# A change to a kernel

A Trainium2 kernel in raw Bass. Each change is traced through the code before it is run; then its result is given, and at the end why.

## The inputs

From the reference program:

~~~python
kernel_name = 'mk_xattn_seq_d2_seqx_r8_e36e69'
~~~

The reference program's inputs, by name, type and shape:

~~~text
x: float32 [64, 128, 128]
ctx_1024: float32 [64, 77, 128]
mask_Bx1xSxS2_fk0: float32 [64, 1, 128, 77]
L0_xattn_Wq: float32 [128, 128]
L0_xattn_bq: float32 [128]
L0_xattn_Wk: float32 [128, 128]
L0_xattn_bk: float32 [128]
L0_xattn_Wv: float32 [128, 128]
L0_xattn_bv: float32 [128]
L0_xattn_Wo: float32 [128, 128]
L0_xattn_bo: float32 [128]
L0_xattn_gamma: float32 [128]
L0_xattn_beta: float32 [128]
L1_xattn_attn_norm_w: float32 [128]
L1_xattn_to_qkv_w: float32 [128, 3072]
L1_xattn_to_out_w: float32 [1024, 128]
L1_xattn_persist_mem: float32 [16, 16, 64]
L1_xattn_mem_pool_norm_w: float32 [128]
L1_xattn_to_mem_tokens_w: float32 [128, 128]
L1_xattn_ff_norm_w: float32 [128]
L1_xattn_ff_w1: float32 [128, 682]
L1_xattn_ff_b1: float32 [682]
L1_xattn_ff_w2: float32 [341, 128]
L1_xattn_ff_b2: float32 [128]
~~~

## The kernel

This version passes the check below. Parts that the changes do not touch are left out, as marked.

~~~python
from contextlib import ExitStack
from functools import partial
import numpy as np
import concourse.bass as bass
from concourse import mybir
ALU = mybir.AluOpType
ACT = mybir.ActivationFunctionType
F32 = mybir.dt.float32
BF16 = mybir.dt.bfloat16
F32R = mybir.dt.float32r
AX_X = mybir.AxisListType.X
B, S, D = 64, 128, 128
S2 = 77
H = 16
HD0 = D // H
GROUP = 4
DH = 64
INNER = H * DH
PAIRS = H // 2
SEG = 64
NSEG = S // SEG
NPM, NM = 16, 16
PRE = 1 + NPM
VROW = HD0 + 1
KEYS = SEG + PRE
VW = DH + 1
DFF = 341
FCH = 3
FROWS = [128, 128, DFF - 256]
LN_EPS, RMS_EPS = 1e-5, 1.1920929e-07
CLAMP = 50.0
BANK = 512
NEG = -1e30
CHUNKS = 4
QK = ("q0", "k0", "q1", "k1")
def banks(ctx, nc, psum, stage, first_bank, n_banks, tasks, same_bank=()):
    names = [t[0] for t in tasks]
    steps_on = [n > 0 and name not in same_bank for n, name in enumerate(names)]
    place = [sum(steps_on[:n + 1]) % n_banks for n in range(len(names))]
    fills = [ctx.enter_context(nc.semaphore(f"{stage}_bank{first_bank + n}_filled")) for n in range(n_banks)]
    def in_bank_of(task):
        n = names.index(task)
        users = [m for m in range(len(names)) if place[m] == place[n]]
        return users, users.index(n)
    def at(task):
        return psum[:, first_bank + place[names.index(task)], :]
    def fill(task):
        return fills[place[names.index(task)]]
    def is_filled(task, seq):
        users, position = in_bank_of(task)
        return fill(task), seq * len(users) + (position + 1)
    def is_free(task, seq):
        users, position = in_bank_of(task)
        _, read, k, per_seq = tasks[users[position - 1]]
        if position > 0:
            return read, seq * per_seq + k
        return read, 0 if first(seq) else seq * per_seq + (k - per_seq)
    return at, fill, is_filled, is_free
def steps(semaphore, *names):
    return semaphore, lambda name, seq: seq * len(names) + (names.index(name) + 1)
def wait(eng, signal_count):
    signal, count = signal_count
    if not (isinstance(count, int) and count <= 0):
        eng.wait_ge(signal, count)
def passed(eng, signal):
    eng.sem_inc(signal, 1)
def first(seq):
    return isinstance(seq, int) and seq == 0
def build(nc, seq_pack, mask_t, ctx_in, cross_pack, cols_pack, rows_pack, to_qkv_w, to_out_w, persist_mem, to_mem_tokens_w, ff_w1, ff_w2,
          c_rope, c_tables, c_select, out):
    with ExitStack() as ctx:
        def sb(name, shape, dt=F32):
            return ctx.enter_context(nc.sbuf_tensor(name, shape, dt))
        def sem(name):
            return ctx.enter_context(nc.semaphore(name))
        psum = ctx.enter_context(nc.psum_tensor("psum", [128, 8, BANK], F32))
        memv_dram = nc.dram_tensor("memv_dram", (B, INNER), F32, kind="Internal").ap()
        cross_w = sb("cross_w", [128, 5 * D + GROUP])
        wq, wk, wv, wo, ident = (cross_w[:, D * n:D * (n + 1)] for n in range(5))
        wqkv = sb("wqkv", [D, 3 * INNER])
        wqkv_hi, wqkv_lo = (sb(n, [D, 3 * INNER], F32R) for n in ("wqkv_hi", "wqkv_lo"))
        wout = sb("wout", [128, PAIRS, D])
        wmem = sb("wmem", [D, D])
        w1 = sb("w1", [D, 2 * DFF])
        w2 = sb("w2", [128, FCH, D])
        cols = sb("cols", [128, 6 + 2 * FCH])
        BQ, BK, BV, NW, PW, FW = range(6)
        ff_bias = cols[:, 6:].rearrange("p (a c) -> p a c", a=2)
        half_bg = sb("half_bg", [128, FCH])
        rows = sb("rows", [128, 4, D])
        bo_rep, ga_rep, be_rep, b2_rep = (rows[:, n, :] for n in range(4))
        ident_b = sb("ident_b", [128, 128], BF16)
        rope = sb("rope", [128, 2, DH])
        headmask = cross_w[:, 5 * D:]
        causal_b = sb("causal_b", [128, SEG], BF16)
        select_b = sb("select_b", [128, H, KEYS], BF16)
        shift_b = sb("shift_b", [128, S], BF16)
        seq_in = sb("seq_in", [128, S + S2 + D])
        xT, ctxT, x_sb = seq_in[:, 0:S], seq_in[:, S:S + S2], seq_in[:, S + S2:]
        maskT = sb("maskT", [S2, S])
        wT = sb("wT", [S2, S])
        xb = sb("xb", [S, D])
        q0T = sb("q0T", [D, S])
        k0T = sb("k0T", [D, S2])
        kmask = sb("kmask", [D, GROUP, S2])
        v0 = sb("v0", [S2, H, VROW])
        z0 = sb("z0", [S2, H, S])
        rden0 = sb("rden0", [S, H])
        c0 = sb("c0", [S, D])
        c0T = sb("c0T", [D, S])
        r0 = sb("r0", [S, D])
# ... lines 112 to 142 left out
        HALF = (S2 + 1) // 2
# ... lines 144 to 163 left out
        zeros_set = sem("zeros_set")
# ... lines 165 to 167 left out
        setup_pe, setup_act, setup_dve, setup_pool = sem("setup_pe"), sem("setup_act"), sem("setup_dve"), sem("setup_pool")
        memv_stored = sem("memv_stored")
        dve_passed, pool_passed, sp_passed = sem("dve_passed"), sem("pool_passed"), sem("sp_passed")
        inputs_in = sem("inputs_in")
        wT_ready = sem("wT_ready")
        xb_ready = sem("xb_ready")
        k0_ready = sem("k0_ready")
        qkv0_ready = sem("qkv0_ready")
        kmask_ready = sem("kmask_ready")
        z_ready = sem("z_ready")
        clip_ready = sem("clip_ready")
        exp0_ready = sem("exp0_ready")
        c0_ready = sem("c0_ready")
        c0T_ready = sem("c0T_ready")
        var0_ready, rstd0_ready = sem("var0_ready"), sem("rstd0_ready")
# ... lines 183 to 211 left out
        sT_ready = sem("sT_ready")
        tanh_step = sem("tanh_step")
        silu_ready = sem("silu_ready")
        out_ready = sem("out_ready")
        out_stored = sem("out_stored")
        cross_at, cross_fill, cross_filled, cross_free = banks(ctx, nc, psum, "cross", 0, 2, [
            ("qkv", qkv0_ready, 1, 1), *[(f"score{t}", z_ready, t + 1, 4) for t in range(4)],
            ("pv", c0_ready, 1, 1), ("c0T", c0T_ready, 1, 1), ("wo", r_ready, 1, 1)])
        self_at, self_fill, self_filled, self_free = banks(ctx, nc, psum, "self", 2, 4, [
            ("xnT", xnT_lo_ready, 1, 1), ("q0", rope_ready, 1, 4), ("k0", rope_ready, 2, 4), ("v0", v_ready, 1, 2),
            ("q1", rope_ready, 3, 4), ("k1", rope_ready, 4, 4),
            *[(f"{name}T", q_ready if name[0] == "q" else k_ready, int(name[1]) + 1, 2) for name in QK],
            ("v1", v_ready, 2, 2),
# ... lines 225 to 241 left out
        CROSS_WEIGHTS_IN, WEIGHTS_IN = 16 * len(cross_loads), 16 * len(weight_loads)
        chunk = [slice(HALF * k // CHUNKS, HALF * (k + 1) // CHUNKS) for k in range(CHUNKS)]
        def columns(name):
            lo = INNER * (name[0] == "k") + BANK * int(name[1])
            return slice(lo, lo + BANK)
        block = ctx.enter_context(nc.Block())
        def pipeline(eng, body, rest_of_setup=lambda: None):
            body(0, None, None)
            rest_of_setup()
            body(1, 0, None)
            body(2, 1, 0)
            with eng.Fori(1, B - 2) as i:
                body(i + 2, i + 1, i)
            body(None, B - 1, B - 2)
            body(None, None, B - 1)
        @block.sync
        def _(sp):
            for dst, src in cross_loads:
                sp.dma_start(dst, src).then_inc(cross_w_in, 16)
            def rest_of_setup():
                sp.dma_start(wqkv[:], to_qkv_w).then_inc(wqkv_in, 16)
                for k, tokens in enumerate(chunk):
                    for half in range(2):
                        n = min(tokens.stop, S2 - HALF * half) - tokens.start
                        lo = HALF * half + tokens.start
                        sp.dma_start(ctx_all[B * half:B * (half + 1), tokens.start:tokens.start + n, :],
                                     ctx_in[:, lo:lo + n, :]).then_inc(ctx_all_in[k], 16)
                for dst, src in weight_loads:
                    sp.dma_start(dst, src).then_inc(w_in, 16)
                sp.wait_ge(zeros_set, 3)
                for s in range(NSEG):
                    sp.dma_start(vall[s][SEG + 1:KEYS, 0:H * VW].rearrange("n (h w) -> n h w", h=H)[:, :, 0:DH],
                                 persist_mem.rearrange("h n d -> n h d")).then_inc(pm_v_in, 16)
            def store(f):
                sp.wait_ge(out_ready, f + 1)
                passed(sp, sp_passed)
                sp.dma_start(out[bass.ds(f, 1), :, :].rearrange("b s d -> (b s) d"), out_sb[:]).then_inc(out_stored, 16)
            def body(c, a, f):
                if c is not None:
                    if not first(c):
                        wait(sp, cross_filled("qkv", c - 1))
                        passed(sp, sp_passed)
                    wait(sp, (xb_ready, c))
                    passed(sp, sp_passed)
                    wait(sp, (wT_ready, c))
                    passed(sp, sp_passed)
                    sp.dma_start(seq_in[:], seq_pack[bass.ds(c, 1), :, :].rearrange("b p n -> (b p) n")).then_inc(inputs_in, 16)
                    sp.dma_start(maskT[:], mask_t[bass.ds(c, 1), :, :].rearrange("b k s -> (b k) s")).then_inc(inputs_in, 16)
                if a is not None:
                    if first(a):
                        sp.wait_ge(setup_act, 4)
                        sp.dma_start(memv_dram, memv[:]).then_inc(memv_stored, 16)
                        sp.wait_ge(memv_stored, 16)
                    else:
                        wait(sp, self_filled("pv3", a - 1))
                        passed(sp, sp_passed)
                    for s in range(NSEG):
                        sp.dma_start(vall[s][SEG:SEG + 1, 0:H * VW].rearrange("n (h w) -> n h w", h=H)[:, :, 0:DH],
                                     memv_dram[bass.ds(a, 1), :].rearrange("b (h d) -> b h d", h=H)).then_inc(memv_in, 16)
                if f is not None and not first(f):
                    store(f - 1)
            pipeline(sp, body, rest_of_setup)
            store(B - 1)
            sp.wait_ge(out_stored, 16 * B)
        @block.gpsimd
        def _(pool):
            nc.gpsimd.memset(nhalf[:], -0.5).then_inc(nhalf_set, 1)
            for t in (*vall, half_gate, tanh_gate):
                nc.gpsimd.memset(t[:], 0.0).then_inc(zeros_step, 1)
            nc.gpsimd.memset(v0[:], 1.0).then_inc(zeros_set, 1)
            pool.wait_ge(zeros_step, 4)
            for s in range(NSEG):
                nc.gpsimd.memset(vall[s][:, 0:H * VW].rearrange("n (h w) -> n h w", h=H)[:, :, DH:VW], 1.0).then_inc(zeros_step, 1)
            pool.wait_ge(zeros_step, 6)
            for s in range(NSEG):
                mem_col = vall[s][SEG:SEG + 1, 0:H * VW].rearrange("n (h w) -> n h w", h=H)[:, :, DH:VW]
                nc.gpsimd.memset(mem_col, float(NM)).then_inc(zeros_set, 1)
            pool.wait_ge(setup_dve, 1)
            def body(c, a, f):
                def rotated(name):
                    pool.wait_ge(rope_ready, a * 4 + (QK.index(name) + 1))
                    sl = columns(name)
                    nc.gpsimd.tensor_tensor(ra[:, sl], ra[:, sl], rb[:, sl], ALU.add).then_inc(rot_ready, 1)
                def clamped(t):
                    lim = CLAMP * float(HD0) ** 0.5
                    zt = z0[:, 4 * t:4 * t + 4, :]
                    pool.wait_ge(z_ready, c * 4 + (t + 1))
                    passed(pool, pool_passed)
                    nc.gpsimd.tensor_scalar(zt, zt, lim, -lim, ALU.min, ALU.max).then_inc(clip_ready, 1)
                if c is not None:
                    pool.wait_ge(k0_ready, c + 1)
                    nc.gpsimd.tensor_tensor(kmask[:], headmask.unsqueeze(2).broadcast_to([D, GROUP, S2]),
                                            k0T[:].unsqueeze(1).broadcast_to([D, GROUP, S2]), ALU.mult).then_inc(kmask_ready, 1)
                if f is not None:
                    pool.wait_ge(ms1_ready, f + 1)
                    nc.gpsimd.tensor_tensor(st1[:, 2:3], st1[:, 0:1], nhalf[:], ALU.pow).then_inc(rms1_ready, 1)
                if a is not None:
                    if first(a):
                        pool.wait_ge(setup_dve, 4)
                        nc.gpsimd.tensor_tensor(pool_st[:, 1:2], pool_st[:, 0:1], nhalf[0:B, :], ALU.pow).then_inc(setup_pool, 1)
                    for name in QK:
                        rotated(name)
# ... lines 344 to 346 left out
                if a is not None:
                    if first(a):
                        pool.wait_ge(setup_act, 3)
                    else:
                        wait(pool, self_filled("score3", a - 1))
                    mk = memk[:, bass.ds(a, 1), :].rearrange("p b c -> p c b").unsqueeze(2).broadcast_to([128, PAIRS, NSEG, 1])
                    nc.gpsimd.tensor_copy(kall[:, :, :, SEG:SEG + 1], mk).then_inc(memk_ready, 1)
                if f is not None:
                    pool.wait_ge(gate_ready, f + 1)
                    wait(pool, (sT_ready, f))
                    nc.gpsimd.tensor_tensor(ug[:], tanh_gate[:], half_gate[:], ALU.mult).then_inc(tanh_step, 1)
                    pool.wait_ge(tanh_step, f + 1)
                    nc.gpsimd.tensor_tensor(ug[:], ug[:], half_gate[:], ALU.add).then_inc(silu_ready, 1)
                if c is not None:
                    pool.wait_ge(inputs_in, c * 32 + 32)
                    wait(pool, (xn_ready, c))
                    nc.gpsimd.tensor_tensor(xb[:], x_sb[:], bo_rep[:], ALU.add).then_inc(xb_ready, 1)
                    if first(c):
                        pool.wait_ge(wqkv_hi_ready, 1)
                        nc.gpsimd.tensor_tensor(wqkv_lo[:], wqkv[:], wqkv_hi[:].bitcast(F32), ALU.subtract).then_inc(wqkv_lo_ready, 1)
                if a is not None:
                    pool.wait_ge(xn_ready, a + 1)
                    wait(pool, (x1_ready, a))
                    passed(pool, pool_passed)
                    nc.gpsimd.tensor_scalar(y_keep[:], y[:], 1.0, 0.0, ALU.mult, ALU.add).then_inc(ykeep_ready, 1)
                if f is not None:
                    pool.wait_ge(x1_ready, f + 1)
                    wait(pool, (out_ready, f))
                    nc.gpsimd.tensor_tensor(x1b[:], x1[:], b2_rep[:], ALU.add).then_inc(x1b_ready, 1)
                if c is not None:
                    pool.wait_ge(var0_ready, c + 1)
                    nc.gpsimd.tensor_tensor(st0[:, 3:4], st0[:, 2:3], nhalf[:], ALU.pow).then_inc(rstd0_ready, 1)
                    pool.wait_ge(ms0_ready, c + 1)
                    nc.gpsimd.tensor_tensor(st0[:, 6:7], st0[:, 4:5], nhalf[:], ALU.pow).then_inc(rms0_ready, 1)
            pipeline(pool, body)
        @block.scalar
        def _(act):
            copy = lambda out, in_, **k: nc.scalar.activation(out, in_, ACT.Copy, **k)
            bank = lambda n: psum[:, n, :]
            act.wait_ge(nhalf_set, 1)
            nc.scalar.activation(table_in[:], nhalf[0:1, :], ACT.Exp)
            act.wait_ge(cross_w_in, CROSS_WEIGHTS_IN)
            act.wait_ge(setup_dve, 1)
            act.wait_ge(zeros_set, 3)
            def rest_of_setup():
                act.wait_ge(w_in, WEIGHTS_IN)
                for n in range(FCH):
                    nc.scalar.mul(half_bg[0:FROWS[n], n:n + 1], ff_bias[0:FROWS[n], 1, n:n + 1], 0.5)
            def memory_tokens():
                act.wait_ge(setup_pe, 3)
                copy(pool_nT[:], bank(6)[:, 0:B], scale=cols[:, PW:PW + 1]).then_inc(setup_act, 1)
                act.wait_ge(setup_pe, 4)
                copy(memT[:], bank(7)[:, 0:B]).then_inc(setup_act, 1)
                act.wait_ge(setup_pe, 5)
                copy(memk[:].rearrange("p b c -> p c b"), bank(6).rearrange("p (c b) -> p c b", c=PAIRS))
                copy(memv[:, 0:BANK], bank(7)[0:B, :], scale=float(NM)).then_inc(setup_act, 1)
                act.wait_ge(setup_pe, 6)
                copy(memv[:, BANK:2 * BANK], bank(6)[0:B, :], scale=float(NM))
                pk = bank(7)[:, 0:PAIRS * NPM].rearrange("p (c n) -> p c n", c=PAIRS)
# ... lines 406 to 408 left out
            def body(c, a, f):
                def values(t):
                    wait(act, self_filled(f"v{t}", a))
                    for s in range(NSEG):
                        dst = vall[s][0:SEG, VW * 8 * t:VW * 8 * (t + 1)].rearrange("n (h w) -> n h w", h=8)[:, :, 0:DH]
                        last = copy(dst, self_at(f"v{t}")[SEG * s:SEG * (s + 1), :].rearrange("n (h d) -> n h d", h=8))
                    last.then_inc(v_ready, 1)
                def turned(t):
                    wait(act, self_filled(f"q{t}T", a))
                    copy(qT[:, 4 * t:4 * t + 4, :].rearrange("p c i -> p (c i)"), self_at(f"q{t}T")).then_inc(q_ready, 1)
                def heads(t):
                    wait(act, ff_filled(f"oT{t}", f))
                    copy(oT[:, 4 * t:4 * t + 4, :].rearrange("p c s -> p (c s)"), ff_at(f"oT{t}")).then_inc(oT_ready, 1)
                def exp_cross(t):
                    act.wait_ge(clip_ready, c * 4 + (t + 1))
                    zt = z0[:, 4 * t:4 * t + 4, :]
                    nc.scalar.activation(zt, zt, ACT.Exp, scale=float(HD0) ** -0.5).then_inc(exp0_ready, 1)
                if a is not None:
                    wait(act, self_filled("xnT", a))
                    copy(xnT_hi[:], self_at("xnT")[:, 0:S], scale=cols[:, NW:NW + 1]).then_inc(xnT_hi_ready, 1)
                if f is not None:
                    heads(0)
                    heads(1)
                if c is not None:
                    wait(act, cross_filled("qkv", c))
                    p = cross_at("qkv")
                    wait(act, (kmask_ready, c))
                    nc.scalar.activation(k0T[:], p[:, S:S + S2], ACT.Identity, bias=cols[:, BK:BK + 1]).then_inc(k0_ready, 1)
                    nc.scalar.activation(q0T[:], p[:, 0:S], ACT.Identity, bias=cols[:, BQ:BQ + 1])
                    copy(v0[:, :, 0:HD0], p[0:S2, 256:384].rearrange("k (h d) -> k h d", h=H)).then_inc(qkv0_ready, 1)
                if f is not None:
                    wait(act, ff_filled("hnT", f))
                    copy(hnT[:], ff_at("hnT")[:, 0:S], scale=cols[:, FW:FW + 1]).then_inc(hnT_ready, 1)
                if c is not None:
                    act.wait_ge(inputs_in, c * 32 + 32)
                    wait(act, (z_ready, c * 4))
                    copy(wT[:], maskT[:], scale=0.5, bias=0.5).then_inc(wT_ready, 1)
                if c is not None and first(c):
                    act.wait_ge(wqkv_in, 16)
                    copy(wqkv_hi[:], wqkv[:]).then_inc(wqkv_hi_ready, 1)
                if a is not None:
# ... lines 450 to 452 left out
                if f is not None:
                    wait(act, ff_filled("gate", f))
                    for n in range(FCH):
                        m = FROWS[n]
# ... lines 457 to 469 left out
                if c is not None:
                    wait(act, cross_filled("c0T", c))
                    copy(c0T[:], cross_at("c0T")[:, 0:S]).then_inc(c0T_ready, 1)
                if a is not None:
                    act.wait_ge(shift_filled, a + 1)
                    copy(shift_b[0:2 * H, :], shift_at[0:2 * H, :]).then_inc(shift_ready, 1)
                    for t in range(4):
                        wait(act, self_filled(f"score{t}", a))
                        nc.scalar.activation(probs[:, 4 * t:4 * t + 4, :].rearrange("k n i -> k (n i)"),
                                             self_at(f"score{t}")[0:KEYS, :], ACT.Exp, scale=float(DH) ** -0.5).then_inc(probs_ready, 1)
            pipeline(act, body, rest_of_setup)
        @block.vector
        def _(dve):
            V = nc.vector
            def then(ins, steps_of, name, seq):
                semaphore, done = steps_of
                ins.then_inc(semaphore, 1)
                wait(dve, (semaphore, done(name, seq)))
            dve.wait_ge(cross_w_in, CROSS_WEIGHTS_IN)
            dve.wait_ge(setup_pe, 1)
            V.tensor_tensor(bo_rep[:], psum[:, 2, 256:256 + D], bo_rep[:], ALU.add).then_inc(setup_dve, 1)
            dve.wait_ge(zeros_set, 3)
            V.memset(ctx_all[B:2 * B, S2 - HALF:HALF, :], 0.0).then_inc(ctx_sums_step, 1)
            dve.wait_ge(ctx_sums_step, 1)
            def sum_tokens(k):
                dve.wait_ge(ctx_all_in[k], 32)
                V.reduce_sum(ctx_sums[:, k, :], ctx_all[:, chunk[k], :].rearrange("p s d -> p d s"), AX_X).then_inc(ctx_sums_step, 1)
            sum_tokens(0)
            sum_tokens(1)
            def rest_of_setup():
                sum_tokens(3)
                dve.wait_ge(ctx_sums_step, CHUNKS + 1)
                V.reduce_sum(ctx_sums[:, CHUNKS, :], ctx_sums[:, 0:CHUNKS, :].rearrange("p s d -> p d s"), AX_X).then_inc(setup_dve, 1)
                dve.wait_ge(w_in, WEIGHTS_IN)
            def context_means():
                dve.wait_ge(setup_pe, 2)
                V.tensor_scalar(pool_n[:, 0, :], psum[0:B, 7, 0:D], 1.0 / S2, None, ALU.mult).then_inc(setup_dve, 1)
                dve.wait_ge(setup_dve, 3)
                V.tensor_tensor_reduce(out=pool_n[:, 1, :], in0=pool_n[:, 0, :], in1=pool_n[:, 0, :], scale=1.0 / D, scalar=RMS_EPS,
                                       op0=ALU.mult, op1=ALU.add, accum_out=pool_st[:, 0:1]).then_inc(setup_dve, 1)
            def normalised_means():
                dve.wait_ge(setup_pool, 1)
                V.tensor_scalar(pool_n[:, 2, :], pool_n[:, 0, :], pool_st[:, 1:2], None, ALU.mult).then_inc(setup_dve, 1)
            def cast_tables():
                V.tensor_copy(ident_b[:], ident[:])
                V.tensor_copy(causal_b[:], stage2[:, 0:SEG])
                V.tensor_copy(shift_b[:], stage2[:, 2 * SEG:2 * SEG + S])
                V.tensor_copy(select_b[:].rearrange("p n k -> p (n k)"), stage[:]).then_inc(consts_cast, 1)
            def body(c, a, f):
                def rotary(name):
                    wait(dve, self_filled(name, a))
                    sl = columns(name)
                    p = self_at(name).rearrange("n (h d) -> n h d", h=8)
                    V.tensor_tensor(ra[:, sl].rearrange("n (h d) -> n h d", h=8), p,
                                    rope[:, 0, :].unsqueeze(1).broadcast_to([S, 8, DH]), ALU.mult)
                    p = self_at(name).rearrange("n (h e t) -> n h e t", h=8, t=2)[:, :, :, ::-1]
                    V.tensor_tensor(rb[:, sl].rearrange("n (h e t) -> n h e t", h=8, t=2), p,
                                    rope[:, 1, :].rearrange("n (e t) -> n e t", t=2).unsqueeze(1).broadcast_to([S, 8, DH // 2, 2]),
                                    ALU.mult).then_inc(rope_ready, 1)
                def masked(t):
                    wait(dve, cross_filled(f"score{t}", c))
                    V.tensor_tensor(z0[:, 4 * t:4 * t + 4, :], cross_at(f"score{t}")[0:S2, :].rearrange("k (h q) -> k h q", h=4),
                                    wT[:].unsqueeze(1).broadcast_to([S2, 4, S]), ALU.mult).then_inc(z_ready, 1)
                def context():
                    wait(dve, cross_filled("pv", c))
                    p = cross_at("pv")[:, 0:H * VROW].rearrange("n (h w) -> n h w", h=H)
                    then(V.reciprocal(rden0[:].unsqueeze(2), p[:, :, HD0:VROW]), cross_steps, "rden0", c)
                    if not first(c):
                        wait(dve, cross_filled("c0T", c - 1))
                    V.tensor_tensor(c0[:].rearrange("n (h d) -> n h d", h=H), p[:, :, 0:HD0],
                                    rden0[:].unsqueeze(2).broadcast_to([S, H, HD0]), ALU.mult).then_inc(c0_ready, 1)
                def normalised(t):
                    wait(dve, self_filled(f"pv{t}", a))
                    p = self_at(f"pv{t}")[:, 0:4 * VW].rearrange("n (h w) -> n h w", h=4)
                    then(V.reciprocal(rden1[:, 4 * t:4 * t + 4].unsqueeze(2), p[:, :, DH:VW]), self_steps, f"rden{t}", a)
                    V.tensor_tensor(o[:].rearrange("i (f n h) d -> i f h n d", f=2, h=2)[:, t // 2, t % 2, :, :], p[:, :, 0:DH],
                                    rden1[:, 4 * t:4 * t + 4].unsqueeze(2).broadcast_to([S, 4, DH]), ALU.mult).then_inc(o_ready, 1)
                if a is not None:
                    dve.wait_ge(xnT_hi_ready, a + 1)
                    V.scalar_tensor_tensor(out=xnT_lo[:], in0=self_at("xnT")[:, 0:S], scalar=cols[:, NW:NW + 1],
                                           in1=xnT_hi[:].bitcast(F32), op0=ALU.mult, op1=ALU.subtract).then_inc(xnT_lo_ready, 1)
                    rotary("q0")
                    if first(a):
                        context_means()
                if f is not None:
                    wait(dve, ff_filled("out", f))
                    dve.wait_ge(ykeep_ready, f + 1)
                    wait(dve, (x1b_ready, f))
                    V.tensor_tensor(x1[:], ff_at("out")[:, 0:D], y_keep[:], ALU.add).then_inc(x1_ready, 1)
                    dve.wait_ge(x1_ready, f + 1)
                    V.tensor_tensor_reduce(out=x1sq[:], in0=x1[:], in1=x1[:], scale=1.0 / D, scalar=RMS_EPS, op0=ALU.mult, op1=ALU.add,
# ... lines 561 to 565 left out
                if f is not None:
                    if not first(f):
                        wait(dve, ff_filled("hnT", f - 1))
                    dve.wait_ge(rms1_ready, f + 1)
                    V.tensor_scalar(hn[:], x1[:], st1[:, 2:3], None, ALU.mult).then_inc(hn_ready, 1)
                if a is not None:
                    rotary("q1")
# ... lines 573 to 642 left out
        def _(pe):
# ... lines 644 to 647 left out
            def rest_of_setup():
                pe.wait_ge(w_in, WEIGHTS_IN)
                pe.wait_ge(wqkv_lo_ready, 1)
            def context_means():
                pe.wait_ge(setup_dve, 2)
                mm(bank(7)[0:B, 0:D], stage2[:, SEG:2 * SEG], ctx_sums[:, CHUNKS, :]).then_inc(setup_pe, 1)
            def memory_tokens():
                pe.wait_ge(setup_dve, 5)
                nc.tensor.transpose(bank(6)[:, 0:B], pool_n[:, 2, :], ident[0:B, 0:B]).then_inc(setup_pe, 1)
                pe.wait_ge(setup_act, 1)
                mm(bank(7)[:, 0:B], wmem[:], pool_nT[:]).then_inc(setup_pe, 1)
                pe.wait_ge(setup_act, 2)
                for n in range(PAIRS):
                    mm(bank(6)[:, B * n:B * (n + 1)], wqkv[:, INNER + 128 * n:INNER + 128 * (n + 1)], memT[:])
                mm(bank(7)[0:B, :], memT[:], wqkv[:, 2 * INNER:2 * INNER + BANK]).then_inc(setup_pe, 1)
                pe.wait_ge(setup_act, 3)
                mm(bank(6)[0:B, :], memT[:], wqkv[:, 2 * INNER + BANK:3 * INNER])
# ... lines 665 to 669 left out
            def body(c, a, f):
                def project(name):
                    lo = INNER * "qkv".index(name[0]) + BANK * int(name[1])
                    wait(pe, self_free(name, a))
                    w = slice(lo, lo + BANK)
                    mm(self_at(name), xnT_hi[:], wqkv_hi[:, w], stop=False)
                    mm(self_at(name), xnT_hi[:], wqkv_lo[:, w], start=False, stop=False)
                    mm(self_at(name), xnT_lo[:], wqkv_hi[:, w], start=False).then_inc(self_fill(name), 1)
                def cross_scores(*groups):
                    for g in groups:
                        wait(pe, cross_free(f"score{g}", c))
                    for r in range(GROUP):
                        for g in groups:
                            rows = slice(32 * g, 32 * (g + 1))
                            last = mm(cross_at(f"score{g}")[0:S2, S * r:S * (r + 1)], kmask[rows, r, :], q0T[rows, :], start=r == 0)
                            if r == GROUP - 1:
                                last.then_inc(cross_fill(f"score{g}"), 1)
                def weigh_cross(g):
                    for h in range(GROUP * g, GROUP * (g + 1)):
                        last = mm(cross_at("pv")[:, VROW * h:VROW * (h + 1)], z0[:, h, :], v0[:, h, :])
                    return last
                def turn(name):
                    wait(pe, self_free(f"{name}T", a))
                    pe.wait_ge(rot_ready, a * 4 + (QK.index(name) + 1))
                    lo = columns(name).start
                    for n in range(4):
                        last = nc.tensor.transpose(self_at(f"{name}T")[:, 128 * n:128 * (n + 1)],
                                                   ra[:, lo + 128 * n:lo + 128 * (n + 1)], ident[:])
                    last.then_inc(self_fill(f"{name}T"), 1)
# ... lines 699 to 713 left out
                def scores(half):
                    wait(pe, self_free(f"score{2 * half + 1}", a))
                    for n in range(4):
                        for s in range(NSEG):
                            for h in range(2):
                                t, dims = 2 * half + h, slice(DH * h, DH * (h + 1))
                                mm(self_at(f"score{t}")[0:KEYS, S * n + SEG * s:S * n + SEG * (s + 1)], kall[dims, 4 * half + n, s, :],
                                   qT[dims, 4 * half + n, SEG * s:SEG * (s + 1)], start=n == 0 and s == 0, stop=False)
                def less_maxima(t):
                    for n in range(4):
                        last = mm(self_at(f"score{t}")[0:KEYS, S * n:S * (n + 1)], select_b[:, 4 * t + n, :], shift_b[:], start=False)
                    last.then_inc(self_fill(f"score{t}"), 1)
                def weigh(t):
                    for n in range(4):
                        for s in range(NSEG):
                            w = VW * head_of(t, n)
                            last = mm(self_at(f"pv{t}")[SEG * s:SEG * (s + 1), VW * n:VW * (n + 1)],
                                      probs[:, 4 * t + n, SEG * s:SEG * (s + 1)], vall[s][:, w:w + VW])
                    last.then_inc(self_fill(f"pv{t}"), 1)
                def turn_heads(t):
                    wait(pe, ff_free(f"oT{t}", f))
                    pe.wait_ge(o_ready, f * 4 + (2 * t + 2))
                    for n in range(4):
                        pair = 4 * t + n
                        last = nc.tensor.transpose(ff_at(f"oT{t}")[:, 128 * n:128 * (n + 1)],
                                                   o[:, 2 * pair:2 * pair + 2, :].rearrange("n h d -> n (h d)"), ident[:])
                    last.then_inc(ff_fill(f"oT{t}"), 1)
# ... lines 741 to 746 left out
                if c is not None:
                    wait(pe, cross_free("qkv", c))
                    pe.wait_ge(inputs_in, c * 32 + 32)
                    p = cross_at("qkv")
                    mm(p[:, 0:S], wq[:], xT[:])
                    mm(p[:, S:S + S2], wk[:], ctxT[:])
                    mm(p[0:S2, 256:256 + D], ctxT[:], wv[:]).then_inc(cross_fill("qkv"), 1)
                if f is not None:
                    turn_heads(1)
# ... lines 756 to 773 left out
                        memory_tokens()
                if f is not None:
                    wait(pe, ff_free("hnT", f))
                    pe.wait_ge(hn_ready, f + 1)
                    nc.tensor.transpose(ff_at("hnT")[:, 0:S], hn[:], ident[:]).then_inc(ff_fill("hnT"), 1)
                if c is not None:
                    pe.wait_ge(qkv0_ready, c + 1)
                    pe.wait_ge(kmask_ready, c + 1)
                    cross_scores(0, 1)
                if f is not None:
                    pe.wait_ge(hnT_ready, f + 1)
                    for name, part in (("gate", 1), ("lin", 0)):
                        wait(pe, ff_free(name, f))
                        for n in range(FCH):
# ... lines 788 to 826 left out
                if c is not None:
                    pe.wait_ge(c0T_ready, c + 1)
                    mm(cross_at("wo")[:, 0:D], c0T[:], wo[:]).then_inc(cross_fill("wo"), 1)
                if a is not None:
                    for t in range(4):
# ... lines 832 to 853 left out
def constants():
    f = np.float32
    inv = (f(1.0) / f(10000.0) ** (np.arange(0, DH, 2, dtype=f) / f(DH))).astype(f)
    ang = (np.arange(S, dtype=f)[:, None] * inv[None, :]).astype(f).astype(np.float64)
    cos, sin = np.cos(ang), np.sin(ang)
    rope = np.stack([np.repeat(cos, 2, 1), np.stack([-sin, sin], -1).reshape(S, DH)], 1).astype(f)
    head = np.arange(D)[:, None] // HD0
    headmask = (head % GROUP == np.arange(GROUP)).astype(f)
    i = np.arange(SEG)
    stack = np.tile(np.eye(SEG), (2, 1)).astype(f)
    causal = np.tile(np.where(i[None, :] > i[:, None], NEG, 0.0), (2, 1)).astype(f)
    shift = np.tile(np.concatenate([np.zeros((64, SEG)), np.where(i[:, None] > i[None, :], NEG, 0.0)]), (1, NSEG)).astype(f)
    select = np.zeros((128, H, KEYS), f)
    for part in range(2):
        for h in range(H):
            select[part * H + h, h, :] = 1.0
    for j in range(SEG):
        select[64 + j, :, j] = 1.0
    return {"ident": np.eye(128, dtype=f), "headmask": headmask, "rope": rope,
            "tables": np.concatenate([causal, stack, shift], 1), "select": select.reshape(128, -1)}
def layout(inputs):
    f = np.float32
    l0 = lambda *names: [inputs[f"L0_xattn_{n}"] for n in names]
    l1 = lambda *names: [inputs[f"L1_xattn_{n}"] for n in names]
    table = constants()
    ff_b1 = np.zeros((128, 2, FCH), f)
    for part, half in enumerate(np.split(l1("ff_b1")[0], 2)):
        for c in range(FCH):
            ff_b1[0:FROWS[c], part, c] = half[128 * c:128 * c + FROWS[c]]
    columns = l0("bq", "bk", "bv") + l1("attn_norm_w", "mem_pool_norm_w", "ff_norm_w")
    x, ctx_in = inputs["x"], inputs["ctx_1024"]
    seq_pack = np.concatenate([x.transpose(0, 2, 1), ctx_in.transpose(0, 2, 1), x], 2)
    return [seq_pack, inputs["mask_Bx1xSxS2_fk0"][:, 0].transpose(0, 2, 1), ctx_in,
            np.concatenate(l0("Wq", "Wk", "Wv", "Wo") + [table["ident"], table["headmask"]], 1),
            np.concatenate([np.stack(columns, 1), ff_b1.reshape(128, -1)], 1),
            np.stack(l0("bo", "gamma", "beta") + l1("ff_b2")),
            *l1("to_qkv_w", "to_out_w", "persist_mem", "to_mem_tokens_w", "ff_w1", "ff_w2"),
            table["rope"], table["tables"], table["select"]]
def kernel(**inputs):
    import concourse.bacc as bacc
    from concourse.bass_utils import run_bass_kernel_spmd
    nc = bacc.Bacc("TRN2", target_bir_lowering=False, num_devices=1)
    arrays, args = {}, []
    for n, value in enumerate(layout(inputs)):
        value = np.ascontiguousarray(value)
        arrays[f"in_{n}"] = value
        args.append(nc.dram_tensor(f"in_{n}", value.shape, mybir.dt.from_np(value.dtype), kind="ExternalInput").ap())
    out = nc.dram_tensor("out", (B, S, D), F32, kind="ExternalOutput").ap()
    build(nc, *args, out)
    return run_bass_kernel_spmd(nc, [arrays], core_ids=[0]).results[0]["out"]
~~~

## The check

Each version is built for the chip and then run in the instruction-level simulator with its race detector on. The run must end, and the outputs must be finite and agree with the reference within bounds. A version can fail by a data race, a semaphore race, a deadlock, NaN or inf, wrong values, a read of memory that it has not written, or a refusal by the build. The simulator fills memory that was never written with NaN and refuses most reads of bytes that still belong to an earlier tile.

## Change 1, to the kernel above

~~~diff
--- before.py
+++ after.py
@@ -75,7 +75,7 @@
             return ctx.enter_context(nc.semaphore(name))
         psum = ctx.enter_context(nc.psum_tensor("psum", [128, 8, BANK], F32))
         memv_dram = nc.dram_tensor("memv_dram", (B, INNER), F32, kind="Internal").ap()
-        cross_w = sb("cross_w", [128, 5 * D + GROUP])
+        cross_w = sb("cross_w", [128, 5 * D])
         wq, wk, wv, wo, ident = (cross_w[:, D * n:D * (n + 1)] for n in range(5))
         wqkv = sb("wqkv", [D, 3 * INNER])
         wqkv_hi, wqkv_lo = (sb(n, [D, 3 * INNER], F32R) for n in ("wqkv_hi", "wqkv_lo"))
@@ -91,7 +91,6 @@
         bo_rep, ga_rep, be_rep, b2_rep = (rows[:, n, :] for n in range(4))
         ident_b = sb("ident_b", [128, 128], BF16)
         rope = sb("rope", [128, 2, DH])
-        headmask = cross_w[:, 5 * D:]
         causal_b = sb("causal_b", [128, SEG], BF16)
         select_b = sb("select_b", [128, H, KEYS], BF16)
         shift_b = sb("shift_b", [128, S], BF16)
@@ -100,9 +99,9 @@
         maskT = sb("maskT", [S2, S])
         wT = sb("wT", [S2, S])
         xb = sb("xb", [S, D])
-        q0T = sb("q0T", [D, S])
-        k0T = sb("k0T", [D, S2])
-        kmask = sb("kmask", [D, GROUP, S2])
+        q_parts = sb("q_parts", [D, 2, S], F32R)
+        k_parts = sb("k_parts", [D, 2, S2 + 1], F32R)
+        q_heads = sb("q_heads", [D, 2, GROUP, S], F32R)
         v0 = sb("v0", [S2, H, VROW])
         z0 = sb("z0", [S2, H, S])
         rden0 = sb("rden0", [S, H])
@@ -171,9 +170,9 @@
         inputs_in = sem("inputs_in")
         wT_ready = sem("wT_ready")
         xb_ready = sem("xb_ready")
-        k0_ready = sem("k0_ready")
         qkv0_ready = sem("qkv0_ready")
-        kmask_ready = sem("kmask_ready")
+        rests_ready = sem("rests_ready")
+        q_heads_in = sem("q_heads_in")
         z_ready = sem("z_ready")
         clip_ready = sem("clip_ready")
         exp0_ready = sem("exp0_ready")
@@ -215,7 +214,7 @@
         out_ready = sem("out_ready")
         out_stored = sem("out_stored")
         cross_at, cross_fill, cross_filled, cross_free = banks(ctx, nc, psum, "cross", 0, 2, [
-            ("qkv", qkv0_ready, 1, 1), *[(f"score{t}", z_ready, t + 1, 4) for t in range(4)],
+            ("qkv", rests_ready, 1, 1), *[(f"score{t}", z_ready, t + 1, 4) for t in range(4)],
             ("pv", c0_ready, 1, 1), ("c0T", c0T_ready, 1, 1), ("wo", r_ready, 1, 1)])
         self_at, self_fill, self_filled, self_free = banks(ctx, nc, psum, "self", 2, 4, [
             ("xnT", xnT_lo_ready, 1, 1), ("q0", rope_ready, 1, 4), ("k0", rope_ready, 2, 4), ("v0", v_ready, 1, 2),
@@ -268,7 +267,7 @@
                                      ctx_in[:, lo:lo + n, :]).then_inc(ctx_all_in[k], 16)
                 for dst, src in weight_loads:
                     sp.dma_start(dst, src).then_inc(w_in, 16)
-                sp.wait_ge(zeros_set, 3)
+                sp.wait_ge(zeros_set, 4)
                 for s in range(NSEG):
                     sp.dma_start(vall[s][SEG + 1:KEYS, 0:H * VW].rearrange("n (h w) -> n h w", h=H)[:, :, 0:DH],
                                  persist_mem.rearrange("h n d -> n h d")).then_inc(pm_v_in, 16)
@@ -287,6 +286,15 @@
                     passed(sp, sp_passed)
                     sp.dma_start(seq_in[:], seq_pack[bass.ds(c, 1), :, :].rearrange("b p n -> (b p) n")).then_inc(inputs_in, 16)
                     sp.dma_start(maskT[:], mask_t[bass.ds(c, 1), :, :].rearrange("b k s -> (b k) s")).then_inc(inputs_in, 16)
+                    if first(c):
+                        rest_of_setup()
+                    else:
+                        wait(sp, cross_filled("score3", c - 1))
+                        passed(sp, sp_passed)
+                    sp.wait_ge(rests_ready, c + 1)
+                    passed(sp, sp_passed)
+                    for r in range(GROUP):
+                        sp.dma_start(q_heads[r::GROUP, :, r, :].bitcast(F32), q_parts[r::GROUP, :, :].bitcast(F32)).then_inc(q_heads_in, 16)
                 if a is not None:
                     if first(a):
                         sp.wait_ge(setup_act, 4)
@@ -300,7 +308,7 @@
                                      memv_dram[bass.ds(a, 1), :].rearrange("b (h d) -> b h d", h=H)).then_inc(memv_in, 16)
                 if f is not None and not first(f):
                     store(f - 1)
-            pipeline(sp, body, rest_of_setup)
+            pipeline(sp, body)
             store(B - 1)
             sp.wait_ge(out_stored, 16 * B)
         @block.gpsimd
@@ -309,6 +317,7 @@
             for t in (*vall, half_gate, tanh_gate):
                 nc.gpsimd.memset(t[:], 0.0).then_inc(zeros_step, 1)
             nc.gpsimd.memset(v0[:], 1.0).then_inc(zeros_set, 1)
+            nc.gpsimd.memset(q_heads[:].bitcast(F32), 0.0).then_inc(zeros_set, 1)
             pool.wait_ge(zeros_step, 4)
             for s in range(NSEG):
                 nc.gpsimd.memset(vall[s][:, 0:H * VW].rearrange("n (h w) -> n h w", h=H)[:, :, DH:VW], 1.0).then_inc(zeros_step, 1)
@@ -328,10 +337,6 @@
                     pool.wait_ge(z_ready, c * 4 + (t + 1))
                     passed(pool, pool_passed)
                     nc.gpsimd.tensor_scalar(zt, zt, lim, -lim, ALU.min, ALU.max).then_inc(clip_ready, 1)
-                if c is not None:
-                    pool.wait_ge(k0_ready, c + 1)
-                    nc.gpsimd.tensor_tensor(kmask[:], headmask.unsqueeze(2).broadcast_to([D, GROUP, S2]),
-                                            k0T[:].unsqueeze(1).broadcast_to([D, GROUP, S2]), ALU.mult).then_inc(kmask_ready, 1)
                 if f is not None:
                     pool.wait_ge(ms1_ready, f + 1)
                     nc.gpsimd.tensor_tensor(st1[:, 2:3], st1[:, 0:1], nhalf[:], ALU.pow).then_inc(rms1_ready, 1)
@@ -387,7 +392,7 @@
             nc.scalar.activation(table_in[:], nhalf[0:1, :], ACT.Exp)
             act.wait_ge(cross_w_in, CROSS_WEIGHTS_IN)
             act.wait_ge(setup_dve, 1)
-            act.wait_ge(zeros_set, 3)
+            act.wait_ge(zeros_set, 4)
             def rest_of_setup():
                 act.wait_ge(w_in, WEIGHTS_IN)
                 for n in range(FCH):
@@ -432,9 +437,9 @@
                 if c is not None:
                     wait(act, cross_filled("qkv", c))
                     p = cross_at("qkv")
-                    wait(act, (kmask_ready, c))
-                    nc.scalar.activation(k0T[:], p[:, S:S + S2], ACT.Identity, bias=cols[:, BK:BK + 1]).then_inc(k0_ready, 1)
-                    nc.scalar.activation(q0T[:], p[:, 0:S], ACT.Identity, bias=cols[:, BQ:BQ + 1])
+                    wait(act, (q_heads_in, c * 64))
+                    nc.scalar.activation(k_parts[:, 0, 0:S2], p[:, S:S + S2], ACT.Identity, bias=cols[:, BK:BK + 1])
+                    nc.scalar.activation(q_parts[:, 0, :], p[:, 0:S], ACT.Identity, bias=cols[:, BQ:BQ + 1])
                     copy(v0[:, :, 0:HD0], p[0:S2, 256:384].rearrange("k (h d) -> k h d", h=H)).then_inc(qkv0_ready, 1)
                 if f is not None:
                     wait(act, ff_filled("hnT", f))
@@ -488,14 +493,12 @@
             dve.wait_ge(cross_w_in, CROSS_WEIGHTS_IN)
             dve.wait_ge(setup_pe, 1)
             V.tensor_tensor(bo_rep[:], psum[:, 2, 256:256 + D], bo_rep[:], ALU.add).then_inc(setup_dve, 1)
-            dve.wait_ge(zeros_set, 3)
+            dve.wait_ge(zeros_set, 4)
             V.memset(ctx_all[B:2 * B, S2 - HALF:HALF, :], 0.0).then_inc(ctx_sums_step, 1)
             dve.wait_ge(ctx_sums_step, 1)
             def sum_tokens(k):
                 dve.wait_ge(ctx_all_in[k], 32)
                 V.reduce_sum(ctx_sums[:, k, :], ctx_all[:, chunk[k], :].rearrange("p s d -> p d s"), AX_X).then_inc(ctx_sums_step, 1)
-            sum_tokens(0)
-            sum_tokens(1)
             def rest_of_setup():
                 sum_tokens(3)
                 dve.wait_ge(ctx_sums_step, CHUNKS + 1)
@@ -551,6 +554,16 @@
                     rotary("q0")
                     if first(a):
                         context_means()
+                if c is not None:
+                    dve.wait_ge(qkv0_ready, c + 1)
+                    p = cross_at("qkv")
+                    V.scalar_tensor_tensor(out=k_parts[:, 1, 0:S2], in0=p[:, S:S + S2], scalar=cols[:, BK:BK + 1],
+                                           in1=k_parts[:, 0, 0:S2].bitcast(F32), op0=ALU.add, op1=ALU.subtract)
+                    V.scalar_tensor_tensor(out=q_parts[:, 1, :], in0=p[:, 0:S], scalar=cols[:, BQ:BQ + 1],
+                                           in1=q_parts[:, 0, :].bitcast(F32), op0=ALU.add, op1=ALU.subtract).then_inc(rests_ready, 1)
+                    if first(c):
+                        sum_tokens(0)
+                        sum_tokens(1)
                 if f is not None:
                     wait(dve, ff_filled("out", f))
                     dve.wait_ge(ykeep_ready, f + 1)
@@ -678,11 +691,12 @@
                 def cross_scores(*groups):
                     for g in groups:
                         wait(pe, cross_free(f"score{g}", c))
-                    for r in range(GROUP):
+                    for k_part, q_part in ((0, 0), (0, 1), (1, 0)):
                         for g in groups:
                             rows = slice(32 * g, 32 * (g + 1))
-                            last = mm(cross_at(f"score{g}")[0:S2, S * r:S * (r + 1)], kmask[rows, r, :], q0T[rows, :], start=r == 0)
-                            if r == GROUP - 1:
+                            last = mm(cross_at(f"score{g}")[0:S2, :], k_parts[rows, k_part, 0:S2], q_heads[rows, q_part, :, :].rearrange("p r i -> p (r i)"),
+                                      start=(k_part, q_part) == (0, 0), stop=k_part == 1)
+                            if k_part == 1:
                                 last.then_inc(cross_fill(f"score{g}"), 1)
                 def weigh_cross(g):
                     for h in range(GROUP * g, GROUP * (g + 1)):
@@ -777,8 +791,8 @@
                     pe.wait_ge(hn_ready, f + 1)
                     nc.tensor.transpose(ff_at("hnT")[:, 0:S], hn[:], ident[:]).then_inc(ff_fill("hnT"), 1)
                 if c is not None:
-                    pe.wait_ge(qkv0_ready, c + 1)
-                    pe.wait_ge(kmask_ready, c + 1)
+                    pe.wait_ge(rests_ready, c + 1)
+                    pe.wait_ge(q_heads_in, c * 64 + 64)
                     cross_scores(0, 1)
                 if f is not None:
                     pe.wait_ge(hnT_ready, f + 1)
@@ -857,8 +871,6 @@
     ang = (np.arange(S, dtype=f)[:, None] * inv[None, :]).astype(f).astype(np.float64)
     cos, sin = np.cos(ang), np.sin(ang)
     rope = np.stack([np.repeat(cos, 2, 1), np.stack([-sin, sin], -1).reshape(S, DH)], 1).astype(f)
-    head = np.arange(D)[:, None] // HD0
-    headmask = (head % GROUP == np.arange(GROUP)).astype(f)
     i = np.arange(SEG)
     stack = np.tile(np.eye(SEG), (2, 1)).astype(f)
     causal = np.tile(np.where(i[None, :] > i[:, None], NEG, 0.0), (2, 1)).astype(f)
@@ -869,7 +881,7 @@
             select[part * H + h, h, :] = 1.0
     for j in range(SEG):
         select[64 + j, :, j] = 1.0
-    return {"ident": np.eye(128, dtype=f), "headmask": headmask, "rope": rope,
+    return {"ident": np.eye(128, dtype=f), "rope": rope,
             "tables": np.concatenate([causal, stack, shift], 1), "select": select.reshape(128, -1)}
 def layout(inputs):
     f = np.float32
@@ -880,11 +892,13 @@
     for part, half in enumerate(np.split(l1("ff_b1")[0], 2)):
         for c in range(FCH):
             ff_b1[0:FROWS[c], part, c] = half[128 * c:128 * c + FROWS[c]]
-    columns = l0("bq", "bk", "bv") + l1("attn_norm_w", "mem_pool_norm_w", "ff_norm_w")
+    interleaved = lambda w: w.reshape(-1, D // 32, GROUP, HD0).swapaxes(2, 3).reshape(w.shape)
+    bq, bk, bv = l0("bq", "bk", "bv")
+    columns = [interleaved(bq), interleaved(bk), bv] + l1("attn_norm_w", "mem_pool_norm_w", "ff_norm_w")
     x, ctx_in = inputs["x"], inputs["ctx_1024"]
     seq_pack = np.concatenate([x.transpose(0, 2, 1), ctx_in.transpose(0, 2, 1), x], 2)
     return [seq_pack, inputs["mask_Bx1xSxS2_fk0"][:, 0].transpose(0, 2, 1), ctx_in,
-            np.concatenate(l0("Wq", "Wk", "Wv", "Wo") + [table["ident"], table["headmask"]], 1),
+            np.concatenate([interleaved(w) for w in l0("Wq", "Wk")] + l0("Wv", "Wo") + [table["ident"]], 1),
             np.concatenate([np.stack(columns, 1), ff_b1.reshape(128, -1)], 1),
             np.stack(l0("bo", "gamma", "beta") + l1("ff_b2")),
             *l1("to_qkv_w", "to_out_w", "persist_mem", "to_mem_tokens_w", "ff_w1", "ff_w2"),
~~~

### Trace

**1. Hunks in order.**
- `cross_w` loses GROUP columns and `headmask` goes.
- `q0T`, `k0T`, `kmask` become `q_parts`, `k_parts`, `q_heads`, all F32R.
- `k0_ready` and `kmask_ready` become `rests_ready` and `q_heads_in`.
- The reader of cross task "qkv" becomes `rests_ready`.
- SP waits `zeros_set` for 4, runs `rest_of_setup` inside `body(0)`, and issues four DMAs per sequence.
- Pool gains a memset of `q_heads` and loses the `kmask` product.
- ACT writes part 0; DVE writes part 1 and moves `sum_tokens(0)` and `sum_tokens(1)`.
- PE runs three products per score group with new waits.
- Host: `Wq`, `Wk`, `bq`, `bk` are interleaved.

**2. Layout arithmetic.** `interleaved` reshapes 128 columns to (4, 4, 8) and swaps the last two, so column 32g+8r+d moves to 32g+4d+r. Within a block of 32, partition mod 4 is then r. `q_heads[r::GROUP, :, r, :]` takes `q_parts[r::GROUP, :, :]`: 32 partitions, 2 parts, 128 columns on both sides. Row block `32*g` of `q_heads` holds head 4g+r in slot r and zeros elsewhere. The product over 32 rows is the dot product of head 4g+r alone, and its columns S*r match `z0[:, 4t:4t+4]`. Wq, Wk and both biases are permuted alike; `Wv` and `Wo` stay. The packed width is 5*128, equal to the new `cross_w`. The values agree.

**3. Are the zeros written before PE reads them?** `memset(q_heads[:].bitcast(F32), 0.0)` covers all 1024 elements per partition. `zeros_set` now counts v0, q_heads and two `mem_col` writes: 4. SP passes `zeros_set` 4 in `rest_of_setup`, before the first `q_heads` DMA, and PE waits `q_heads_in` 64. Memset, DMA and matmul form a chain. The pad column 77 of `k_parts` is never read, since every access ends at `0:S2`.

**4. Who writes the parts before each read?** ACT writes `k_parts[:, 0, 0:S2]` and `q_parts[:, 0, :]`, then the `v0` copy increments `qkv0_ready`. The Trainium skill's PSUM page makes the ScalarE queue strict FIFO, and its statement that engine-attached updates fire on completion covers the copy. Does the copy cover the two before it? The old code handed `q0T` to PE by the same increment, on that FIFO; the new use has the same form. DVE waits `qkv0_ready` c+1, writes both rests, and the last increments `rests_ready`. SP and PE wait c+1. The two DVE instructions read nothing the other writes.

**5. Overwrites, c=0, 1, middle, 63.** ACT at c waits `q_heads_in` c*64: 0 (skipped), 64, 64c, 4032. Four DMAs of 16 make 64 per sequence, so the count means every earlier DMA has finished reading `q_parts`. It also waits for qkv(c) filled; PE issued that after the scores of c-1, and matmuls complete in order, so `k_parts` is free. DVE's part-1 writes follow ACT. SP overwrites `q_heads` after `cross_filled("score3", c - 1)`: bank 0 users are qkv, score1, score3, c0T, giving count 4(c-1)+3. Score2's last matmul precedes score3's within the pair, so both groups have been read. Closed by that wait.

**6. Semaphore counts.** Can the next sequence's DMA increments help an earlier wait? They follow score3 of c, which PE issues after its own `q_heads_in` wait. ACT's wait at c*64 precedes `rests_ready` c+1, which precedes the next DMAs. For `rests_ready`, increment c+2 needs ACT past 64(c+1), hence SP past its wait for c+1 and PE past qkv(c+1). `qkv0_ready` has one DVE wait per step, ahead of the next increment. Each wait is met by one set only.

**7. PSUM.** Places are qkv 0, score0 1, score1 0, score2 1, score3 0, pv 1, c0T 0, wo 1. DVE reads bank 0 only after ACT's last read. Score1 waits `rests_ready` c+1 through `cross_free`. Each score group fills 512 columns with one `start`, then two accumulating products, with no other group in that bank. Row tiles g=0 and g=1 write different banks, as the page requires.

**8. Does SP now block something it feeds?** At c=0 SP issues the inputs, all setup loads, then waits `rests_ready` 1. DVE needs `zeros_set` 4, `qkv0_ready` 1; ACT needs qkv(0); PE needs inputs. None needs a later SP instruction. `sum_tokens(0)` follows rests on DVE, and its loads are already issued.
At c=1, DVE passes `context_means` first, which needs `setup_pe` 2 and so the sums and weights, all loaded. The memv DMA now comes after `rests_ready` 2, and printed DVE work before rests is, besides `context_means`, only xnT and `rotary("q0")`.
At a middle c, `store(f-1)` comes after rests(c); its data came from an earlier body. ACT runs heads(0), heads(1), then qkv; PE runs qkv, then `turn_heads(1)`, without needing rests. The score3(c-1) wait belongs to the preceding body. The last two bodies have c None and skip the block. No cycle appears among printed lines; the `out_sb` writer and part of PE's order are left out.

**9. Moved sums.** `ctx_all` rows B to 2B at index 38 are memset; chunk 3 has n = 38-29 = 9 there, so the DMA ends at 38 and does not overlap. `sum_tokens(3)` stays in `rest_of_setup`; `sum_tokens(2)` is in left-out lines.

**10. Operands.** DVE takes one PSUM input and one SBUF input, all from partition 0. ACT and DVE write F32R directly; the DMA bitcasts both ends to F32, so nothing casts on the SP queue. Its partition stride of 4 stays in dim 0. A 77-wide F32R stationary operand has no rule in the Trainium skill; the moving operand is 512 contiguous elements and part 1 starts at byte 312. Growth is 5744-2068 bytes per partition, small.

**11. Removed Pool block.** The waits that go are `k0_ready` on Pool, `kmask_ready` on ACT and on PE. Their guards on `k0T` and `kmask` have replacements in steps 4 and 5. Pool's remaining operations keep their own waits.

**12. Weighing.** No fault was found. Precision should hold: the three products omit only lo times lo. The riskiest new access is the DMA overwrite of `q_heads`, closed by `wait(sp, cross_filled("score3", c - 1))`, with ACT's `q_heads_in` wait next. Remaining doubt lies in F32R builder rules for the odd width and in the left-out lines. The forecast is a pass.

Verdict before the run: it passes the check (chance of passing: 82 in 100).

### Result

The version passed the check.

## Why change 1 passed

A near version deadlocked:

~~~text
DeadlockException: Deadlock detected!
simulate(): machine quiescent with 19 timeline(s) still parked — deadlock:
  core 0 I-1235: parked on SemWait { wait: SyncWait { sync_type: semaphore, id: 127, ant_name: Some("rests_ready"), wait_mode: sem_ge_imm, wait_value: Some(1), wait_reg: None }, receive_overhead_ns: 12 }
  core 0 I-222: parked on SemWait { wait: SyncWait { sync_type: semaphore, id: 129, ant_name: Some("z_ready"), wait_mode: sem_ge_imm, wait_value: Some(1), wait_reg: None }, receive_overhead_ns: 8 }
[cut]
~~~

From that version to this one:

~~~diff
--- before.py
+++ after.py
@@ -287,5 +287,7 @@
                     sp.dma_start(seq_in[:], seq_pack[bass.ds(c, 1), :, :].rearrange("b p n -> (b p) n")).then_inc(inputs_in, 16)
                     sp.dma_start(maskT[:], mask_t[bass.ds(c, 1), :, :].rearrange("b k s -> (b k) s")).then_inc(inputs_in, 16)
-                    if not first(c):
+                    if first(c):
+                        rest_of_setup()
+                    else:
                         wait(sp, cross_filled("score3", c - 1))
                         passed(sp, sp_passed)
@@ -307,5 +309,5 @@
                 if f is not None and not first(f):
                     store(f - 1)
-            pipeline(sp, body, rest_of_setup)
+            pipeline(sp, body)
             store(B - 1)
             sp.wait_ge(out_stored, 16 * B)
@@ -498,6 +500,4 @@
                 dve.wait_ge(ctx_all_in[k], 32)
                 V.reduce_sum(ctx_sums[:, k, :], ctx_all[:, chunk[k], :].rearrange("p s d -> p d s"), AX_X).then_inc(ctx_sums_step, 1)
-            sum_tokens(0)
-            sum_tokens(1)
             def rest_of_setup():
                 sum_tokens(3)
@@ -562,4 +562,7 @@
                     V.scalar_tensor_tensor(out=q_parts[:, 1, :], in0=p[:, 0:S], scalar=cols[:, BQ:BQ + 1],
                                            in1=q_parts[:, 0, :].bitcast(F32), op0=ALU.add, op1=ALU.subtract).then_inc(rests_ready, 1)
+                    if first(c):
+                        sum_tokens(0)
+                        sum_tokens(1)
                 if f is not None:
                     wait(dve, ff_filled("out", f))
~~~

The easiest place to break was SP's first trip. `body(0)` now holds `sp.wait_ge(rests_ready, c + 1)`, and SP issues its instructions in order, so any load behind that wait must not be needed by whoever raises `rests_ready`.

In the near version `rest_of_setup` still ran after `body(0)`, so the `ctx_all` loads sat behind the wait. DVE called `sum_tokens(0)` and `sum_tokens(1)` before its pipeline; each begins with `dve.wait_ge(ctx_all_in[k], 32)`, ahead of the only instruction that increments `rests_ready`. SP waited for DVE and DVE for a DMA SP had not issued.

The message shows I-1235 parked on `rests_ready` at 1, which fits SP's wait; it names no engine, and PE waits for the same count. The wait on `z_ready` at 1 (I-222) is likely downstream: without rests there are no scores. The DVE side is cut off, so that half comes from the code.

The passing version removes the cycle from both sides: `if first(c): rest_of_setup()` puts the loads before SP's wait, and the two sums follow the rests on DVE. By the code either edit alone would seem to break this cycle; not run.

The deciding rule comes from the code: before an in-order stream waits on another engine, it must issue what that engine needs to raise the semaphore it waits for.

On a chip. No chip run of this version is shown, and a pass in the simulator leaves that open.

The trace in hindsight. The forecast was right. Step 8 decided it: SP "issues the inputs, all setup loads, then waits `rests_ready` 1", and `sum_tokens(0)` follows the rests with its loads issued. That is the cycle seen in the near run, closed by the printed lines. Step 12 ranked the `q_heads` overwrite as riskiest and did not mention this placement.

Step 11's list of the waits that go is incomplete: PE's `pe.wait_ge(qkv0_ready, c + 1)` goes too. Nothing is lost by it, since PE now waits for `rests_ready`, which DVE raises only after its own `qkv0_ready` wait. The recount agrees: 5744 against 2068 bytes, `q_heads_in` 64 per sequence, score3 at 4(c-1)+3, `zeros_set` 4.

Step 5's order of score2 and score3 rested on left-out lines, as did step 8 for `out_sb` and part of PE's order. The pass settles the doubt about the 77-wide F32R operand for the builder and simulator only.

To carry over. When a new wait is added to an engine's first trip, list the setup instructions still queued behind it and check that the engine raising that semaphore needs none of them first. Check both streams, since moving work on either can make or break the cycle.
